# A change to a kernel

A Trainium2 kernel in raw Bass. Each change is traced through the code before it is run; then its result is given, and at the end why.

## The inputs

From the reference program:

~~~python
kernel_name = 'mk_macaron_d1_jaxref_r8_27e66d'
~~~

The reference program's inputs, by name, type and shape:

~~~text
L0_attn_x: float32 [8, 256, 256]
L0_attn_w_q: float32 [256, 256]
L0_attn_w_k: float32 [256, 256]
L0_attn_w_v: float32 [256, 256]
L0_attn_w_o: float32 [256, 256]
L0_attn_gate: float32 [1]
L0_attn_memories: float32 [4, 256, 256]
L0_attn_memory_norms: float32 [4, 256]
L0_ffn_w_gate: float32 [256, 64]
L0_ffn_w_shared_up: float32 [256, 128]
L0_ffn_w_shared_down: float32 [64, 256]
L0_ffn_w_up: float32 [64, 256, 64]
L0_ffn_w_down: float32 [64, 32, 256]
~~~

## The kernel

This version passes the check below. Parts that the changes do not touch are left out, as marked.

~~~python
from contextlib import ExitStack, contextmanager
import concourse.bass as bass
from concourse import mybir
F32 = mybir.dt.float32
BF16 = mybir.dt.bfloat16
U32 = mybir.dt.uint32
ALU = mybir.AluOpType
ACT = mybir.ActivationFunctionType
AX = mybir.AxisListType
P = 128
B, T, C = 8, 256, 256
N = B * T
NT = N // P
CC = C // P
E, H, HS = 64, 32, 64
# ... lines 16 to 25 stand in the diff
MEM = 4
CLIP = 1e-6
UNITS = 12
Q_SLOTS = (0, 0, 1, 1, 0, 2)
K_SLOTS = (0, 1, 0, 1, 2, 0)
STACK = HD * len(Q_SLOTS)
def need(eng, sem, count):
    if not (isinstance(count, int) and count <= 0):
        eng.wait_ge(sem, count)
class Own:
    def __init__(self, eng, sem):
        self.eng, self.sem, self.base, self.n = eng, sem, 0, 0
    def mark(self, ins):
        ins.then_inc(self.sem, 1)
        self.n += 1
    def settle(self):
        self.eng.wait_ge(self.sem, self.base + self.n)
    def link(self, ins):
        self.mark(ins)
        self.settle()
    @contextmanager
    def loop(self, start, end, per):
        total = self.base + self.n
        with self.eng.Fori(start, end) as i:
            self.base, self.n = i * per + (total - start * per), 0
# ... lines 51 to 57 stand in the diff
            return ctx.enter_context(nc.sbuf_tensor(name, shape, dt))
        def sem(name):
            return ctx.enter_context(nc.semaphore(name))
# ... lines 61 to 68 stand in the diff
        wsd = sb("wsd", [HS, C])
        wup = sb("wup", [P, CC, E, 2 * H])
        wdn = sb("wdn", [P, NG, C])
        X = sb("X", [P, NT, C])
        st = sb("st", [P, NT, 6])
        mean = sb("mean", [P, NT])
# ... lines 75 to 81 stand in the diff
        sh1 = sb("sh1", [P, HS])
        sh = sb("sh", [P, 2, HS])
        shT = sb("shT", [HS, 2, P])
        top8 = sb("top8", [P, 8])
# ... lines 86 to 98 stand in the diff
        hbig = [sb(f"hbig{u}", [P, EG * P]) for u in range(2)]
# ... lines 100 to 106 stand in the diff
        gt = sb("gt", [P, 4])
        mean_w = sb("mean_w", [P, P])
        causal = sb("causal", [P, 4, P], BF16)
        xn = sb("xn", [P, 2, C])
        xT2 = sb("xT2", [P, CC, T])
        qT = sb("qT", [P, CC * T])
        kT = sb("kT", [P, CC * T])
        rest = [sb(f"rest{w}", [P, CC * T]) for w in range(2)]
        part = [sb(f"part{w}", [P, 3, CC * T], BF16) for w in range(2)]
# ... lines 116 to 122 stand in the diff
        sigma = [sb(f"sigma{u}", [P, CC, T]) for u in range(2)]
        raw = sb("raw", [P, 2, MEM])
        rawc = sb("rawc", [P, 2, MEM])
        rel = sb("rel", [P, MEM])
# ... lines 127 to 129 left out
        memo = sb("memo", [P, 2, C])
        negmax = [sb(f"negmax{u}", [P, 4]) for u in range(2)]
        Pr = [sb(f"Pr{u}", [P, 512]) for u in range(2)]
        PT = [sb(f"PT{u}", [P, 512]) for u in range(2)]
# ... lines 134 to 153 stand in the diff
            sem("up_psum"), sem("eg_ready"), sem("h_ready"), sem("hT_psum"), sem("hT_ready"))
        y_psum, ya_ready, yb_ready = sem("y_psum"), sem("ya_ready"), sem("yb_ready")
        acc_set = [sem("acc_set0"), sem("acc_set1")]
        acc_done = [sem("acc_done0"), sem("acc_done1")]
        fin_loaded = [sem(f"fin_loaded{c}") for c in range(4)]
        summed, stored = sem("summed"), sem("stored")
        aw_loaded, gate_exp, gate_ready = sem("aw_loaded"), sem("gate_exp"), sem("gate_ready")
        xn2_ready, xT2_psum, xT2_ready = sem("xn2_ready"), sem("xT2_psum"), sem("xT2_ready")
        q_psum, q_ready, k_psum, k_ready, v_psum, v_ready = (
            sem("q_psum"), sem("q_ready"), sem("k_psum"), sem("k_ready"), sem("v_psum"), sem("v_ready"))
        expq_ready, sigma_ready = sem("expq_ready"), sem("sigma_ready")
        pool_own = sem("pool_own")
        thirds_ready, thirds_stored = sem("thirds_ready"), sem("thirds_stored")
        stacked = [sem("stacked0"), sem("stacked1")]
        raw_psum, raw_ready, rel_psum, rel_ready, wm_ready = (
            sem("raw_psum"), sem("raw_ready"), sem("rel_psum"), sem("rel_ready"), sem("wm_ready"))
        mem_psum, mem_used = sem("mem_psum"), sem("mem_used")
        s_psum, max_ready, p_ready, pt_psum, pt_ready, pv_done = (
            sem("s_psum"), sem("max_ready"), sem("p_ready"), sem("pt_psum"), sem("pt_ready"), sem("pv_done"))
        mix_ready, mixT_psum, mixT_ready, wo_psum, wo_used = (
            sem("mix_ready"), sem("mixT_psum"), sem("mixT_ready"), sem("wo_psum"), sem("wo_used"))
# ... lines 175 to 201 stand in the diff
                    for c in range(3):
# ... lines 203 to 229 stand in the diff
                    tiles = slice(4 * c, 4 * c + 4)
                    sp.dma_start(X[:, tiles, :], acc_t[0][:, tiles, :]).then_inc(fin_loaded[c], 16)
                    sp.dma_start(fin[:, tiles, :], acc_t[1][:, tiles, :]).then_inc(fin_loaded[c], 16)
            def stack(b, u):
                for w, (name, slots) in enumerate(((QS, Q_SLOTS), (KS, K_SLOTS))):
                    sp.wait_ge(thirds_ready, 2 * b + w + 1)
                    if u_first(b):
                        pass
                    else:
                        sp.wait_ge(stacked[u], (b - u) * (8 * 2 * len(Q_SLOTS)))
                    for k in range(3):
                        sp.dma_start(thirds[u, w, k].rearrange("(c p) t -> p c t", p=P),
                                     part[w][:, k, :].rearrange("p (c t) -> p c t", c=CC)).then_inc(thirds_stored, 16)
                    sp.wait_ge(thirds_stored, (2 * b + w + 1) * 48)
                    if not u_first(b):
                        sp.wait_ge(s_psum, (b - 1) * UNITS)
                    for s_, k in enumerate(slots):
                        sp.dma_start(name[u][HD * s_:HD * s_ + HD, :, :],
                                     thirds[u, w, k].rearrange("(h d) t -> d h t", d=HD)).then_inc(stacked[u], 16)
            def u_first(b):
                return isinstance(b, int) and b < 2
# ... lines 251 to 256 stand in the diff
                    attention_()
            for c in range(4):
                sp.wait_ge(summed, NT * (layers - 1) + 4 * c + 4)
                tiles = slice(4 * c, 4 * c + 4)
                sp.dma_start(out_t[:, tiles, :], X[:, tiles, :]).then_inc(stored, 16)
            sp.wait_ge(stored, 64)
# ... lines 263 to 269 stand in the diff
                g.memset(V[u][:], 1.0).then_inc(const_ready, 1)
# ... lines 271 to 281 stand in the diff
            pool.wait_ge(pool_own, 1)
            g.affine_select(out=causal[:], in_=causal[:], compare_op=ALU.is_ge, fill=-1e9, base=0,
                            pattern=[[0, 4], [-1, P]], channel_multiplier=1).then_inc(const_ready, 1)
# ... lines 285 to 319 stand in the diff
                    pool.wait_ge(thirds_stored, b * 96 - 48 + 48 * w)
                base = 1 + 8 * b + 4 * w
                g.tensor_copy(part[w][:, 0, :], src[:]).then_inc(pool_own, 1)
                pool.wait_ge(pool_own, base + 1)
                g.tensor_tensor(rest[w][:], src[:], part[w][:, 0, :], ALU.subtract).then_inc(pool_own, 1)
                pool.wait_ge(pool_own, base + 2)
                g.tensor_copy(part[w][:, 1, :], rest[w][:]).then_inc(pool_own, 1)
                pool.wait_ge(pool_own, base + 3)
                g.tensor_tensor(rest[w][:], rest[w][:], part[w][:, 1, :], ALU.subtract).then_inc(pool_own, 1)
                pool.wait_ge(pool_own, base + 4)
                g.tensor_copy(part[w][:, 2, :], rest[w][:]).then_inc(thirds_ready, 1)
            def attention_():
                pool.wait_ge(var_ready, 2)
                g.tensor_tensor(rstd[:], ve[:], minus_half[:], ALU.pow).then_inc(rstd_ready, 1)
# ... lines 334 to 336 left out
            for f in range(layers):
                moe(f)
                if attention and f == 0:
                    attention_()
        @block.scalar
        def _(act):
            a = nc.scalar
# ... lines 344 to 349 stand in the diff
                    s = 2 * i + u + NT * f
                    act.wait_ge(proj_ready, s + 1)
                    a.activation(en[:, u, :], bank[2 + u][:, HS:2 * HS + E], ACT.Exp, scale=-1.0).then_inc(e_ready, 1)
                def copy_shT(i, u):
                    s = 2 * i + u + NT * f
                    act.wait_ge(shT_psum, s + 1)
                    a.activation(shT[:, u, :], bank[5][0:HS, 0:P], ACT.Copy).then_inc(shT_ready, 1)
                def step(i, u, last=False):
# ... lines 358 to 363 left out
                with act.Fori(0, HALF - 1) as i:
                    step(i, 0)
                    step(i, 1)
# ... lines 367 to 372 stand in the diff
                    act.wait_ge(hT_psum, 2 * i + u + NG * f + 1)
                    a.activation(hT[u][:], bank[4][:], ACT.Copy).then_inc(hT_ready, 1)
                def exp_up(i, u):
                    act.wait_ge(up_psum, 2 * i + u + NG * f + 1)
                    v = bank[2 + u][:, 0:EG * 2 * H].rearrange("p (e h) -> p e h", e=EG)
                    a.activation(eg[u][:], v[:, :, 0:H], ACT.Exp, scale=-1.0).then_inc(eg_ready, 1)
                def copy_y(i, u):
                    act.wait_ge(y_psum, 2 * i + u + NG * f + 1)
                    if not (isinstance(i, int) and i == 0):
                        act.wait_ge(acc_done[0], i * 64 + (32 * u - 48 + ADDS * f))
                        act.wait_ge(acc_done[1], i * 64 + (32 * u - 48 + ADDS * f))
                    a.activation(ysb[u][:, 0:2, :], bank[5][:].rearrange("p (e c) -> p e c", e=2), ACT.Copy)\
                     .then_inc(ya_ready, 1)
# ... lines 386 to 411 left out
            def copy_qT(b, u):
# ... lines 413 to 415 left out
                a.activation(qT[:], bank[6][:], ACT.Copy).then_inc(q_ready, 1)
                act.wait_ge(q_ready, b + 1)
                a.activation(sigma[u][:].rearrange("p c t -> p (c t)"), qT[:], ACT.Exp).then_inc(expq_ready, 1)
            def copy_kT(b):
                act.wait_ge(k_psum, b + 1)
                need(act, thirds_ready, 2 * b)
                a.activation(kT[:], bank[6][:], ACT.Copy, scale=HD ** -0.5).then_inc(k_ready, 1)
            def copy_xT2(b):
                act.wait_ge(xT2_psum, b + 1)
                a.activation(xT2[:].rearrange("p c t -> p (c t)"), bank[7][:], ACT.Copy).then_inc(xT2_ready, 1)
# ... lines 426 to 429 left out
            def body(b, u, first=False, last=False):
                for n in range(UNITS):
# ... lines 432 to 439 left out
                    if n == 3 and not first:
                        act.wait_ge(mixT_psum, b)
                        a.activation(mixT[:].rearrange("p c t -> p (c t)"), bank[7][:], ACT.Copy).then_inc(mixT_ready, 1)
# ... lines 443 to 447 left out
            def attention_():
# ... lines 449 to 460 left out
                a.activation(mixT[:].rearrange("p c t -> p (c t)"), bank[7][:], ACT.Copy).then_inc(mixT_ready, 1)
            for f in range(layers):
                moe(f)
                if attention and f == 0:
                    attention_()
        @block.vector
        def _(dve):
            v = nc.vector
            own = Own(dve, dve_own)
            def stats(t):
                own.mark(v.bn_stats(st[:, t, :], X[:, t, :]))
            def variance():
                own.settle()
                own.mark(v.tensor_tensor(mean[:], st[:, :, 1], st[:, :, 4], ALU.add))
                own.mark(v.tensor_tensor(dev[:], st[:, :, 1], st[:, :, 4], ALU.subtract))
                own.link(v.tensor_tensor(ve[:], st[:, :, 2], st[:, :, 5], ALU.add))
                own.mark(v.tensor_scalar(mean[:], mean[:], 0.5, None, ALU.mult))
                own.mark(v.tensor_scalar(ve[:], ve[:], 1.0 / C, LN_EPS, ALU.mult, ALU.add))
                own.link(v.scalar_tensor_tensor(dev[:], dev[:], 0.25, dev[:], ALU.mult, ALU.mult))
# ... lines 480 to 499 stand in the diff
                    dve.wait_ge(e_ready, s + 1)
                    own.link(v.tensor_scalar_add(sg[:, u, 0:HS + E], en[:, u, :], 1.0))
                    own.link(v.reciprocal(sg[:, u, 0:HS + E], sg[:, u, 0:HS + E]))
                    own.mark(v.tensor_tensor(sh1[:], proj[:, HS:2 * HS], sg[:, u, 0:HS], ALU.mult))
                    own.link(v.max(top8[:], sg[:, u, HS:HS + E]))
                    v.tensor_tensor(sh[:, u, :], proj[:, 0:HS], sh1[:], ALU.mult).then_inc(sh_ready, 1)
                    own.mark(v.reduce_sum(ssum[:, 0:1], top8[:, 0:TOPK], AX.X))
                    own.link(v.memset(top8[:, TOPK:8], -1.0))
                    own.mark(v.reciprocal(ssum[:, 1:2], ssum[:, 0:1]))
                    own.link(v.match_replace(rep[:], top8[:], sg[:, u, HS:], -1.0))
# ... lines 510 to 570 stand in the diff
                def copy_y(i, u):
                    dve.wait_ge(y_psum, 2 * i + u + NG * f + 1)
                    if not (isinstance(i, int) and i == 0):
                        dve.wait_ge(acc_done[0], i * 64 + (32 * u - 32 + ADDS * f))
                        dve.wait_ge(acc_done[1], i * 64 + (32 * u - 32 + ADDS * f))
                    v.tensor_copy(ysb[u][:, 2:4, :], bank[6][:].rearrange("p (e c) -> p e c", e=2)).then_inc(yb_ready, 1)
# ... lines 577 to 585 left out
                with own.loop(1, NG // 2 - 1, 14) as i:
                    estep(i, 0)
                    estep(i, 1)
                estep(NG // 2 - 1, 0)
                estep(NG // 2 - 1, 1, last=True)
                for c in range(4):
                    dve.wait_ge(fin_loaded[c], 32 * (f + 1))
                    with own.loop(4 * c, 4 * c + 4, 1 if f + 1 < layers else 0) as t:
                        v.tensor_tensor(X[:, t, :], X[:, t, :], fin[:, t, :], ALU.add).then_inc(summed, 1)
                        if f + 1 < layers:
                            dve.wait_ge(summed, NT * f + t + 1)
# ... lines 597 to 614 left out
            def sigmas(b, u):
# ... lines 616 to 618 left out
                v.scalar_tensor_tensor(flat, qT[:], 0.0, flat, ALU.max, ALU.add).then_inc(sigma_ready, 1)
# ... lines 620 to 622 left out
            def rels(b):
                dve.wait_ge(rel_psum, b + 1)
                own.link(v.tensor_copy(rel[:], bank[6][:, 16:16 + MEM]))
                v.tensor_reduce(wsc[:, 0:1], rel[:], AX.X, ALU.max, negate=True).then_inc(rel_ready, 1)
# ... lines 627 to 651 left out
            def finalise(b):
# ... lines 653 to 664 left out
                v.tensor_tensor(mix[:], mix[:], memo[:], ALU.add).then_inc(mix_ready, 1)
            def residual(b):
                dve.wait_ge(wo_psum, b + 1)
                x2 = X[:, bass.ds(2 * b, 2), :]
                v.tensor_tensor(x2, x2, bank[7][:].rearrange("p (t c) -> p t c", t=2), ALU.add).then_inc(wo_used, 1)
# ... lines 670 to 694 left out
            def attention_():
                dve.wait_ge(gate_exp, 1)
                own.link(v.tensor_scalar_add(gt[:, 1:2], gt[:, 1:2], 1.0))
                own.link(v.reciprocal(gt[:, 2:3], gt[:, 1:2]))
                own.link(v.tensor_scalar(gt[:, 3:4], gt[:, 2:3], -1.0, 1.0, ALU.mult, ALU.add))
# ... lines 700 to 703 left out
                with own.loop(0, B // 2 - 1, 2 * 19) as i:
# ... lines 705 to 711 left out
            for f in range(layers):
                moe(f)
                if attention and f == 0:
                    attention_()
# ... lines 716 to 729 stand in the diff
                        last = m.matmul(bank[2 + u][:, 0:2 * HS + E], xT[:, u, P * c:P * c + P], wtok[:, c, :],
# ... lines 731 to 743 stand in the diff
                    pe.wait_ge(shT_ready, s + 1)
                    m.matmul(bank[6 + u][:, 0:C], shT[:, u, :], wsd[:], start=True, stop=True).then_inc(shd_psum, 1)
                project(0, 0)
                project(0, 1)
                turn(0, 0)
                shared_down(0, 0)
                with pe.Fori(0, HALF - 1) as i:
                    project(i + 1, 0)
                    turn(i, 1)
                    shared_down(i, 1)
                    project(i + 1, 1)
                    turn(i + 1, 0)
# ... lines 756 to 766 stand in the diff
                        last.then_inc(sem_, 1)
                def up(i, u):
                    gi = 2 * i + u
                    pe.wait_ge(xd0_ready, gi + NG * f + 1)
                    pe.wait_ge(xd1_ready, gi + NG * f + 1)
                    for e in range(EG):
                        for c in range(CC):
                            last = m.matmul(bank[2 + u][:, 2 * H * e:2 * H * e + 2 * H], xdT[u][:, c, P * e:P * e + P],
                                            wup[:, c, EG * gi + e, :], start=(c == 0), stop=(c == CC - 1))
                    last.then_inc(up_psum, 1)
                def turn_hidden(i, u):
                    pe.wait_ge(h_ready, 2 * i + u + NG * f + 1)
                    for e in range(EG):
                        last = m.transpose(bank[4][:, P * e:P * e + P], hbig[u][:, P * e:P * e + P], ident[:])
                    last.then_inc(hT_psum, 1)
                def down(i, u):
                    gi = 2 * i + u
                    pe.wait_ge(hT_ready, gi + NG * f + 1)
                    if f or not isinstance(i, int) or i > 0 or u > 0:
                        pe.wait_ge(ya_ready, gi + NG * f)
                        pe.wait_ge(yb_ready, gi + NG * f)
                    for e in range(EG):
                        last = m.matmul(bank[5 + e // 2][:, C * (e % 2):C * (e % 2) + C], hT[u][:, P * e:P * e + P],
                                        wdn[:, gi, :], start=True, stop=True)
                    last.then_inc(y_psum, 1)
                def estep(i, u, last=False):
                    if not last:
                        turn_rows(i + u, 1 - u)
                    turn_hidden(i, u)
# ... lines 796 to 801 stand in the diff
                with pe.Fori(0, NG // 2 - 1) as i:
                    estep(i, 1)
                    estep(i + 1, 0)
                estep(NG // 2 - 1, 1, last=True)
            def scores(b, u, n):
# ... lines 807 to 813 left out
                for i, h in enumerate(heads):
                    m.matmul(out_[:, w * i:w * i + w], QS[u][:, h, q0:q0 + P], KS[u][:, h, 0:w],
                             start=(i == 0), stop=False, skip_group_check=True)
                diag = out_[:].rearrange("p (h t) -> p h t", t=w)[:, :, w - P:w]
                m.matmul(diag, identb[:], causal[:, 0:len(heads), :], start=False, stop=True,
# ... lines 819 to 906 left out
            def body(b, u, first=False, last=False):
                for n in range(UNITS):
# ... lines 909 to 924 left out
                    if n >= 2:
                        values(b, u, n - 2)
                    elif not first:
# ... lines 928 to 934 stand in the diff
                v_job(0)
                body(0, 0, first=True)
                with pe.Fori(0, B // 2 - 1) as i:
# ... lines 938 to 945 left out
            for f in range(layers):
                moe(f)
                if attention and f == 0:
                    attention_()
def kernel(L0_attn_x, L0_attn_w_q, L0_attn_w_k, L0_attn_w_v, L0_attn_w_o, L0_attn_gate, L0_attn_memories,
# ... lines 951 to 956 left out
    arrays = {
        "x": np.asarray(L0_attn_x).reshape(N, C),
        "w_tok": chunked(np.concatenate([np.asarray(L0_ffn_w_shared_up), np.asarray(L0_ffn_w_gate)], axis=1)),
        "w_shared_down": np.asarray(L0_ffn_w_shared_down),
        "w_up": np.asarray(L0_ffn_w_up).reshape(E, CC, P, 2 * H).transpose(2, 1, 0, 3),
        "w_down": np.asarray(L0_ffn_w_down).reshape(NG, P, C).transpose(1, 0, 2),
        "w_q": chunked(np.asarray(L0_attn_w_q).T),
        "w_k": chunked(np.asarray(L0_attn_w_k).T),
        "w_v": chunked(np.asarray(L0_attn_w_v).T),
        "w_o": chunked(np.asarray(L0_attn_w_o).T),
        "memories": chunked(np.asarray(L0_attn_memories).transpose(1, 0, 2).reshape(C, MEM * C)),
        "norms": chunked(np.asarray(L0_attn_memory_norms).T),
        "gate": np.asarray(L0_attn_gate).reshape(1, 1),
    }
    arrays = {k: np.ascontiguousarray(a) for k, a in arrays.items()}
# ... lines 972 to 980 stand in the diff
~~~

## The check

Each version is built for the chip and then run in the instruction-level simulator with its race detector on. The run must end, and the outputs must be finite and agree with the reference within bounds. A version can fail by a data race, a semaphore race, a deadlock, NaN or inf, wrong values, a read of memory that it has not written, or a refusal by the build. The simulator fills memory that was never written with NaN and refuses most reads of bytes that still belong to an earlier tile.

## Change 1, to the kernel above

~~~diff
--- before.py
+++ after.py
@@ -16,10 +16,12 @@
 TOPK, CAP = 6, 128
 EG = 4
 NG = E // EG
-ROW = C + E
+META = E + 1
+ROW = C + META
+SLOTS = E * CAP
+TABLE = SLOTS + TOPK * N
+DUMP = N + P
 HALF = NT // 2
-KEY0 = 2 * N
-DUMP = N + P
 LN_EPS = 1e-5
 NHEAD = 16
 HD = C // NHEAD
@@ -51,7 +53,7 @@
             yield i
             assert self.n == per, (self.n, per)
         self.base, self.n = total + (end - start) * per, 0
-def program(nc, x_in, w_tok, w_shared_down, w_up, w_down, w_q, w_k, w_v, w_o, memories, norms, gate, thirds, out, xn_rows, acc, layers=2, attention=True):
+def program(nc, x_in, w_tok, w_shared_down, w_up, w_down, w_q, w_k, w_v, w_o, memories, norms, gate, thirds, out, table, acc, layers=2, attention=True):
     ctx = ExitStack()
     with ctx:
         def sb(name, shape, dt=F32):
@@ -61,8 +63,11 @@
         bank = [ctx.enter_context(nc.psum_tensor(f"bank{i}", [P, 512], F32)) for i in range(8)]
         ident = sb("ident", [P, P])
         identb = sb("identb", [P, P], BF16)
-        keybase = sb("keybase", [P, HALF * P])
-        dump_row = sb("dump_row", [P, 1])
+        before = sb("before", [P, P], BF16)
+        ones = sb("ones", [P, P], BF16)
+        expert_no = sb("expert_no", [P, E])
+        slot_end = sb("slot_end", [P, E])
+        over_row = sb("over_row", [P, NT * TOPK])
         zrow = sb("zrow", [P, ROW])
         minus_half = sb("minus_half", [P, NT])
         wtok = sb("wtok", [P, CC, 2 * HS + E])
@@ -75,7 +80,7 @@
         dev = sb("dev", [P, NT])
         ve = sb("ve", [P, NT])
         rstd = sb("rstd", [P, NT])
-        xnw = sb("xnw", [P, 2, ROW])
+        rows = sb("rows", [P, NT, ROW])
         xT = sb("xT", [P, 2, CC * P])
         en = sb("en", [P, 2, HS + E])
         sg = sb("sg", [P, 2, HS + E + 2])
@@ -86,13 +91,16 @@
         rep = sb("rep", [P, E + 2])
         ssum = sb("ssum", [P, 3])
         mask = sb("mask", [P, 2, E], BF16)
-        K1 = sb("K1", [P, HALF * P])
-        L1 = sb("L1", [P, CAP])
-        K2 = sb("K2", [E, 2 * CAP])
-        L2 = sb("L2", [E, CAP])
-        ikey = sb("ikey", [P, E])
+        chosen = sb("chosen", [P, E], BF16)
+        end_of = sb("end_of", [P, 2, E])
+        fits = sb("fits", [P, E])
+        key = sb("key", [P, E])
+        key8 = sb("key8", [P, 8])
+        over = sb("over", [P, TOPK])
+        slot = sb("slot", [P, NT, TOPK], U32)
         IDX = sb("IDX", [P, E], U32)
         xg = [sb(f"xg{u}", [P, EG, ROW]) for u in range(2)]
+        meta = [sb(f"meta{u}", [P, EG, META]) for u in range(2)]
         xdT_both = sb("xdT", [P, 2, CC, EG * P])
         xdT = [xdT_both[:, u] for u in range(2)]
         eg = [sb(f"eg{u}", [P, EG, H]) for u in range(2)]
@@ -100,7 +108,7 @@
         hT = [sb(f"hT{u}", [P, EG * P]) for u in range(2)]
         ysb_both = sb("ysb", [P, 2, EG, C])
         ysb = [ysb_both[:, u] for u in range(2)]
-        fin = sb("fin", [P, NT, C])
+        fin = rows[:].rearrange("p t c -> p (t c)")[:, 0:NT * C].rearrange("p (t c) -> p t c", c=C)
         wq, wk, wv, wo = (sb(n, [P, CC, C]) for n in ("wq", "wk", "wv", "wo"))
         mems = sb("mems", [P, CC, MEM * C])
         nrm = sb("nrm", [P, CC, MEM])
@@ -116,7 +124,7 @@
         def stacks(ap, count):
             flat = ap.bitcast(BF16).rearrange("p (u h t) -> p u h t", u=count, h=NHEAD)
             return [flat[0:STACK, u] for u in range(count)]
-        QS = stacks(fin[:].rearrange("p t c -> p (t c)"), 2)
+        QS = stacks(rows[:].rearrange("p t c -> p (t c)")[:, 0:NT * C], 2)
         KS = stacks(ysb_both[:].rearrange("p u e c -> p (u e c)"), 1) + \
             stacks(xdT_both[:].rearrange("p u c s -> p (u c s)"), 1)
         V = [sb(f"V{u}", [P, 2, NHEAD, HD + 1]) for u in range(2)]
@@ -134,20 +142,19 @@
         rl = sb("rl", [P, 2, NHEAD])
         mix = sb("mix", [P, 2, C])
         mixT = sb("mixT", [P, CC, T])
-        x_loaded, w_loaded = sem("x_loaded"), sem("w_loaded")
+        x_loaded, tok_loaded, w_loaded = sem("x_loaded"), sem("tok_loaded"), sem("w_loaded")
         const_set, const_ready = sem("const_set"), sem("const_ready")
         dve_own = sem("dve_own")
         var_ready, rstd_ready = sem("var_ready"), sem("rstd_ready")
         xn_ready, xT_psum, xT_ready, proj_ready, e_ready = (
             sem("xn_ready"), sem("xT_psum"), sem("xT_ready"), sem("proj_ready"), sem("e_ready"))
-        sh_ready, mask_ready, wrow_ready = sem("sh_ready"), sem("mask_ready"), sem("wrow_ready")
-        maskT_psum, keys_done, shT_psum, shT_ready = (
-            sem("maskT_psum"), sem("keys_done"), sem("shT_psum"), sem("shT_ready"))
+        sh_ready, mask_ready, weights_ready = sem("sh_ready"), sem("mask_ready"), sem("weights_ready")
+        empty_set, table_set, ids_set = sem("empty_set"), sem("table_set"), sem("ids_set")
+        chosen_ready, slot_psum, slot_ready, shT_psum, shT_ready = (
+            sem("chosen_ready"), sem("slot_psum"), sem("slot_ready"), sem("shT_psum"), sem("shT_ready"))
         shd_psum, x_shared = sem("shd_psum"), sem("x_shared")
-        row_stored = [sem("row_stored0"), sem("row_stored1")]
-        lists_ready, listsT_psum, idx_ready = (
-            sem("lists_ready"), sem("listsT_psum"), sem("idx_ready"))
-        gathered = [sem("gathered0"), sem("gathered1")]
+        row_ready, dispatched, meta_ready, idx_ready = sem("row_ready"), sem("dispatched"), sem("meta_ready"), sem("idx_ready")
+        slots_loaded = [sem("slots_loaded0"), sem("slots_loaded1")]
         t0_psum, t1_psum, xd0_ready, xd1_ready = (
             sem("t0_psum"), sem("t1_psum"), sem("xd0_ready"), sem("xd1_ready"))
         up_psum, eg_ready, h_ready, hT_psum, hT_ready = (
@@ -175,27 +182,25 @@
         ZPARTS = NT // 4 + 1
         INIT = [16 * NT, 16 * ZPARTS]
         ADDS = 16 * E // 2
-        def tile_of(i, u):
-            return i + HALF * u
         block = ctx.enter_context(nc.Block())
         @block.sync
         def _(sp):
             x_t = x_in.rearrange("(t p) c -> p t c", p=P)
             out_t = out.rearrange("(t p) c -> p t c", p=P)
-            rows_t = xn_rows[0:N, :].rearrange("(t p) c -> p t c", p=P)
+            slots_t = table[0:SLOTS, :].rearrange("(e p) c -> p e c", p=P)
+            empty = zrow[:].rearrange("p (o c) -> p o c", o=1)
             acc_t = [a[0:N, :].rearrange("(t p) c -> p t c", p=P) for a in acc]
             sp.dma_start(X[:], x_t).then_inc(x_loaded, 16)
-            sp.dma_start(wtok[:], w_tok).then_inc(w_loaded, 16)
-            sp.dma_start(wsd[:], w_shared_down).then_inc(w_loaded, 16)
+            sp.dma_start(wtok[:], w_tok).then_inc(tok_loaded, 16)
+            sp.dma_start(wsd[:], w_shared_down).then_inc(tok_loaded, 16)
+            sp.wait_ge(empty_set, 2)
+            for c in range(8):
+                sp.dma_start(slots_t[:, 8 * c:8 * c + 8, :], empty.to_broadcast([P, 8, ROW])).then_inc(table_set, 16)
             sp.dma_start(wup[:], w_up).then_inc(w_loaded, 16)
             sp.dma_start(wdn[:], w_down).then_inc(w_loaded, 16)
             for w, src in ((wq, w_q), (wk, w_k), (wv, w_v), (wo, w_o), (mems, memories), (nrm, norms)):
                 sp.dma_start(w[:], src).then_inc(aw_loaded, 16)
             sp.dma_start(gt[:, 0:1], gate.to_broadcast([P, 1])).then_inc(aw_loaded, 16)
-            sp.wait_ge(const_set, 1)
-            for u in range(2):
-                sp.dma_start(xn_rows[N + 64 * u:N + 64 * u + 64, :], zrow[64 * u:64 * u + 64, :])\
-                  .then_inc(row_stored[u], 16)
             def moe(f):
                 if f:
                     sp.wait_ge(fin_loaded[3], 32)
@@ -203,27 +208,23 @@
                         sp.wait_ge(fin_loaded[c], 32)
                 zeros = zrow[:, 0:C].rearrange("p (o c) -> p o c", o=1)
                 for c in range(ZPARTS):
-                    rows = acc[1][4 * P * c:min(4 * P * (c + 1), DUMP), :].rearrange("(t p) c -> p t c", p=P)
-                    sp.dma_start(rows, zeros.to_broadcast(list(rows.shape))).then_inc(acc_set[1], 16)
+                    part_ = acc[1][4 * P * c:min(4 * P * (c + 1), DUMP), :].rearrange("(t p) c -> p t c", p=P)
+                    sp.dma_start(part_, zeros.to_broadcast(list(part_.shape))).then_inc(acc_set[1], 16)
                 if not f:
                     sp.dma_start(acc[0][N:DUMP, :], zrow[:, 0:C]).then_inc(w_loaded, 16)
-                def store_rows(i, u):
-                    s = 2 * i + u + NT * f
-                    sp.wait_ge(wrow_ready, s + 1)
-                    sp.dma_start(rows_t[:, tile_of(i, u), :], xnw[:, u, :]).then_inc(row_stored[u], 16)
-                def store_x(i, u):
-                    s = 2 * i + u + NT * f
-                    sp.wait_ge(x_shared, s + 1)
-                    sp.dma_start(acc_t[0][:, tile_of(i, u), :], X[:, tile_of(i, u), :]).then_inc(acc_set[0], 16)
-                store_rows(0, 0)
-                with sp.Fori(0, HALF - 1) as i:
-                    store_rows(i, 1)
-                    store_x(i, 0)
-                    store_rows(i + 1, 0)
-                    store_x(i, 1)
-                store_rows(HALF - 1, 1)
-                store_x(HALF - 1, 0)
-                store_x(HALF - 1, 1)
+                with sp.Fori(0, NT) as t:
+                    sp.wait_ge(x_shared, t + NT * f + 1)
+                    sp.dma_start(acc_t[0][:, bass.ds(t, 1), :], X[:, bass.ds(t, 1), :]).then_inc(acc_set[0], 16)
+                def load_group(i, u):
+                    sp.dma_start(xg[u][:], slots_t[:, bass.ds(EG * (2 * i + u), EG), :]).then_inc(slots_loaded[u], 16)
+                sp.wait_ge(dispatched, 16 * TOPK * NT * (f + 1))
+                load_group(0, 0)
+                load_group(0, 1)
+                with sp.Fori(1, NG // 2) as i:
+                    for u in range(2):
+                        sp.wait_ge(t1_psum, 2 * i + (u - 1 + NG * f))
+                        sp.wait_ge(meta_ready, 2 * i + (u - 1 + NG * f))
+                        load_group(i, u)
                 for r in range(2):
                     sp.wait_ge(acc_done[r], ADDS * (f + 1))
                 for c in range(4):
@@ -251,6 +252,10 @@
             def attention_():
                 for b in range(B):
                     stack(b, b % 2)
+                    if b == 1:
+                        for c in range(8):
+                            sp.dma_start(slots_t[:, 8 * c:8 * c + 8, C:],
+                                         empty[:, :, C:].to_broadcast([P, 8, META])).then_inc(table_set, 16)
             for f in range(layers):
                 moe(f)
                 if attention and f == 0:
@@ -263,7 +268,9 @@
         @block.gpsimd
         def _(pool):
             g = nc.gpsimd
-            g.memset(zrow[:], 0.0).then_inc(const_set, 1)
+            g.memset(zrow[:, 0:ROW - 1], 0.0).then_inc(empty_set, 1)
+            g.iota(zrow[:, ROW - 1:ROW], [[0, 1]], base=N, channel_multiplier=1,
+                   allow_small_or_imprecise_dtypes=True).then_inc(empty_set, 1)
             g.memset(causal[:], 0.0).then_inc(pool_own, 1)
             g.memset(mean_w[:], 1.0 / T).then_inc(const_ready, 1)
             for u in range(2):
@@ -271,11 +278,16 @@
             for m in (ident, identb, hbig[0], hbig[1]):
                 g.memset(m[:], 0.0).then_inc(const_set, 1)
             g.memset(minus_half[:], -0.5).then_inc(const_set, 1)
-            g.iota(keybase[:], [[-1, HALF * P]], base=KEY0, channel_multiplier=0,
+            g.memset(before[:], 1.0).then_inc(const_set, 1)
+            g.memset(ones[:], 1.0).then_inc(const_set, 1)
+            for m, step, base in ((expert_no, 1, 0), (slot_end, CAP, CAP)):
+                g.iota(m[:], [[step, E]], base=base, channel_multiplier=0,
+                       allow_small_or_imprecise_dtypes=True).then_inc(const_set, 1)
+            g.iota(over_row[:], [[P, NT * TOPK]], base=SLOTS + 1, channel_multiplier=1,
                    allow_small_or_imprecise_dtypes=True).then_inc(const_set, 1)
-            g.iota(dump_row[:], [[0, 1]], base=N, channel_multiplier=1,
-                   allow_small_or_imprecise_dtypes=True).then_inc(const_set, 1)
-            pool.wait_ge(const_set, 8)
+            pool.wait_ge(const_set, 10)
+            g.affine_select(out=before[:], in_=before[:], compare_op=ALU.is_gt, fill=0.0, base=0,
+                            pattern=[[1, P]], channel_multiplier=-1).then_inc(const_ready, 1)
             for m in (ident, identb):
                 g.affine_select(out=m[:], in_=m[:], compare_op=ALU.not_equal, fill=1.0, base=0,
                                 pattern=[[-1, P]], channel_multiplier=1).then_inc(const_ready, 1)
@@ -285,35 +297,34 @@
             def moe(f):
                 pool.wait_ge(var_ready, 2 * f + 1)
                 g.tensor_tensor(rstd[:], ve[:], minus_half[:], ALU.pow).then_inc(rstd_ready, 1)
-                pool.wait_ge(idx_ready, f + 1)
-                for u in range(2):
-                    pool.wait_ge(row_stored[u], 16 * (1 + HALF * (f + 1)))
+                g.iota(rows[:, :, ROW - 1], [[P, NT]], base=0, channel_multiplier=1,
+                       allow_small_or_imprecise_dtypes=True).then_inc(ids_set, 1)
+                pool.wait_ge(ids_set, f + 1)
+                pool.wait_ge(table_set, 128 * (f + 1))
+                for t in range(NT):
+                    pool.wait_ge(row_ready, t + 1 + NT * f)
+                    pool.wait_ge(weights_ready, t + 1 + NT * f)
+                    pool.wait_ge(slot_ready, t + 1 + NT * f)
+                    for k in range(TOPK):
+                        g.indirect_dma_start(out=table[:, :],
+                                             out_offset=bass.IndirectOffsetOnAxis(slot[:, t, k:k + 1], 0),
+                                             in_=rows[:, t, :], in_offset=None).then_inc(dispatched, 16)
                 for r in range(2):
                     pool.wait_ge(acc_set[r], INIT[r] * (f + 1))
-                def gather(gi, e):
-                    g.indirect_dma_start(out=xg[gi % 2][:, e, :], out_offset=None, in_=xn_rows[:, :],
-                                         in_offset=bass.IndirectOffsetOnAxis(IDX[:, EG * gi + e:EG * gi + e + 1], 0))\
-                     .then_inc(gathered[gi % 2], 16)
-                def scatter(gi, e):
-                    r = e % 2
-                    if e == 0:
-                        pool.wait_ge(ya_ready, gi + NG * f + 1)
-                    if e == 2:
-                        pool.wait_ge(yb_ready, gi + NG * f + 1)
-                    if 2 * gi + e // 2 > 0:
-                        pool.wait_ge(acc_done[r], (2 * gi + e // 2) * 16 + ADDS * f)
-                    g.indirect_dma_start(out=acc[r][:, :],
-                                         out_offset=bass.IndirectOffsetOnAxis(IDX[:, EG * gi + e:EG * gi + e + 1], 0),
-                                         in_=ysb[gi % 2][:, e, :], in_offset=None, compute_op=ALU.add)\
-                     .then_inc(acc_done[r], 16)
-                for gi in range(NG + 2):
-                    if 2 <= gi < NG:
-                        pool.wait_ge(h_ready, gi - 1 + NG * f)
+                for gi in range(NG):
                     for e in range(EG):
-                        if gi < NG:
-                            gather(gi, e)
-                        if gi >= 2:
-                            scatter(gi - 2, e)
+                        r = e % 2
+                        if e == 0:
+                            pool.wait_ge(idx_ready, gi + NG * f + 1)
+                            pool.wait_ge(ya_ready, gi + NG * f + 1)
+                        if e == 2:
+                            pool.wait_ge(yb_ready, gi + NG * f + 1)
+                        if 2 * gi + e // 2 > 0:
+                            pool.wait_ge(acc_done[r], (2 * gi + e // 2) * 16 + ADDS * f)
+                        g.indirect_dma_start(out=acc[r][:, :],
+                                             out_offset=bass.IndirectOffsetOnAxis(IDX[:, EG * gi + e:EG * gi + e + 1], 0),
+                                             in_=ysb[gi % 2][:, e, :], in_offset=None, compute_op=ALU.add)\
+                         .then_inc(acc_done[r], 16)
             def thirds_of(src, ready, w, b):
                 pool.wait_ge(ready, b + 1)
                 if not (isinstance(b, int) and b == 0):
@@ -344,6 +355,9 @@
             def moe(f):
                 def copy_xT(i, u):
                     s = 2 * i + u + NT * f
+                    act.wait_ge(xn_ready, s + 1)
+                    a.activation(rows[:, bass.ds(2 * i + u, 1), 0:C].rearrange("p o c -> p (o c)"), xn[:, u, :], ACT.Copy)\
+                     .then_inc(row_ready, 1)
                     act.wait_ge(xT_psum, s + 1)
                     a.activation(xT[:, u, :], bank[u][:, 0:CC * P], ACT.Copy).then_inc(xT_ready, 1)
                 def exp_gates(i, u):
@@ -367,6 +381,10 @@
                 step(HALF - 1, 0)
                 step(HALF - 1, 1, last=True)
                 def copy_xd(i, u):
+                    act.wait_ge(slots_loaded[u], i * 16 + 16 * (NG // 2 * f + 1))
+                    if not (isinstance(i, int) and 2 * i + u < 2 and not f):
+                        act.wait_ge(h_ready, 2 * i + u + NG * f - 1)
+                    a.activation(meta[u][:], xg[u][:, :, C:ROW], ACT.Copy).then_inc(meta_ready, 1)
                     act.wait_ge(t0_psum, 2 * i + u + NG * f + 1)
                     a.activation(xdT[u][:, 0, :], bank[0][:], ACT.Copy).then_inc(xd0_ready, 1)
                 def copy_hT(i, u):
@@ -480,20 +498,21 @@
                 v.tensor_tensor(ve[:], ve[:], dev[:], ALU.add).then_inc(var_ready, 1)
             own.mark(v.memset(sg[:, 0, HS + E:], -1.0))
             own.mark(v.memset(sg[:, 1, HS + E:], -1.0))
-            dve.wait_ge(const_set, 8)
-            own.mark(v.tensor_scalar_add(keybase[E:P, :], keybase[E:P, :], -float(HALF * P)))
+            dve.wait_ge(const_set, 10)
             dve.wait_ge(x_loaded, 16)
             with own.loop(0, NT, 1) as t:
                 stats(t)
             variance()
             def moe(f):
                 dve.wait_ge(rstd_ready, 2 * f + 1 if attention else f + 1)
+                v.tensor_copy(chosen[:], expert_no[:]).then_inc(chosen_ready, 1)
                 def normalise(i, u):
-                    s = 2 * i + u + NT * f
-                    t = tile_of(i, u)
-                    dve.wait_ge(row_stored[u], 16 * (1 + HALF * f) + i * 16)
-                    v.tensor_scalar(xnw[:, u, 0:C], X[:, t, :], mean[:, bass.ds(t, 1)], rstd[:, bass.ds(t, 1)],
-                                    ALU.subtract, ALU.mult).then_inc(xn_ready, 1)
+                    t = 2 * i + u
+                    if f or not (isinstance(i, int) and i == 0):
+                        dve.wait_ge(xT_psum, t + NT * f - 1)
+                        dve.wait_ge(row_ready, t + NT * f - 1)
+                    v.tensor_scalar(xn[:, u, :], X[:, bass.ds(t, 1), :].rearrange("p o c -> p (o c)"), mean[:, bass.ds(t, 1)],
+                                    rstd[:, bass.ds(t, 1)], ALU.subtract, ALU.mult).then_inc(xn_ready, 1)
                 def route(i, u):
                     s = 2 * i + u + NT * f
                     proj = bank[2 + u]
@@ -510,61 +529,62 @@
                     v.tensor_tensor(mask[:, u, :], rep[:, 0:E], sg[:, u, HS:HS + E], ALU.is_lt).then_inc(mask_ready, 1)
                     own.link(v.tensor_scalar(ssum[:, 2:3], ssum[:, 1:2], 0.5, None, ALU.mult))
                     dve.wait_ge(mask_ready, s + 1)
-                    v.scalar_tensor_tensor(xnw[:, u, C:ROW], sg[:, u, HS:HS + E], ssum[:, 2:3], mask[:, u, :],
-                                           ALU.mult, ALU.mult).then_inc(wrow_ready, 1)
-                def collect(i, u):
-                    s = 2 * i + u + NT * f
-                    t = tile_of(i, u)
-                    q = slice(64 * u, 64 * u + 64)
-                    dve.wait_ge(maskT_psum, s + 1)
-                    v.tensor_tensor(K1[q, bass.ds(P * i, P)], bank[4][q, 0:P], keybase[q, bass.ds(P * i, P)], ALU.mult)\
-                     .then_inc(keys_done, 1)
-                    dve.wait_ge(shd_psum, s + 1)
-                    v.scalar_tensor_tensor(X[:, t, :], bank[6 + u][:, 0:C], 0.5, X[:, t, :], ALU.mult, ALU.add)\
+                    own.mark(v.tensor_tensor(end_of[:, u, :], slot_end[:], mask[:, u, :], ALU.mult))
+                    v.scalar_tensor_tensor(rows[:, bass.ds(2 * i + u, 1), C:C + E].rearrange("p o c -> p (o c)"),
+                                           sg[:, u, HS:HS + E], ssum[:, 2:3], mask[:, u, :],
+                                           ALU.mult, ALU.mult).then_inc(weights_ready, 1)
+                def place(i, u):
+                    t = 2 * i + u
+                    s = t + NT * f
+                    at = bank[4][:, 0:E]
+                    dve.wait_ge(slot_psum, s + 1)
+                    own.link(v.tensor_tensor(fits[:], at, end_of[:, u, :], ALU.is_lt))
+                    own.link(v.scalar_tensor_tensor(key[:], at, 1.0, fits[:], ALU.add, ALU.mult))
+                    v.tensor_tensor(chosen[:], chosen[:], mask[:, u, :], ALU.add).then_inc(chosen_ready, 1)
+                    own.link(v.max(key8[:], key[:]))
+                    own.link(v.scalar_tensor_tensor(over[:], key8[:, 0:TOPK], 0.0, over_row[:, bass.ds(TOPK * t, TOPK)],
+                                                    ALU.is_equal, ALU.mult))
+                    v.scalar_tensor_tensor(slot[:, bass.ds(t, 1), :].rearrange("p o k -> p (o k)"), key8[:, 0:TOPK], -1.0,
+                                           over[:], ALU.add, ALU.add).then_inc(slot_ready, 1)
+                def add_shared(i, u):
+                    t = 2 * i + u
+                    x = X[:, bass.ds(t, 1), :].rearrange("p o c -> p (o c)")
+                    dve.wait_ge(shd_psum, t + NT * f + 1)
+                    v.scalar_tensor_tensor(x, bank[6 + u][:, 0:C], 0.5, x, ALU.mult, ALU.add)\
                      .then_inc(x_shared, 1)
                 normalise(0, 0)
                 normalise(0, 1)
                 route(0, 0)
-                with own.loop(0, HALF - 1, 18) as i:
+                with own.loop(0, HALF - 1, 28) as i:
                     normalise(i + 1, 0)
                     route(i, 1)
-                    collect(i, 0)
+                    place(i, 0)
+                    add_shared(i, 0)
                     normalise(i + 1, 1)
                     route(i + 1, 0)
-                    collect(i, 1)
+                    place(i, 1)
+                    add_shared(i, 1)
                 route(HALF - 1, 1)
-                collect(HALF - 1, 0)
-                collect(HALF - 1, 1)
-                dve.wait_ge(keys_done, NT * (f + 1))
-                def top_keys(lists, keys):
-                    for r in range(CAP // 8):
-                        own.link(v.max(lists[:, 8 * r:8 * r + 8], keys[:]))
-                        own.link(v.match_replace(keys[:], lists[:, 8 * r:8 * r + 8], keys[:], 0.0))
-                top_keys(L1, K1)
-                own.mark(v.tensor_copy(K2[:, 0:CAP], L1[0:E, :]))
-                own.link(v.tensor_copy(K2[:, CAP:], L1[E:P, :]))
-                top_keys(L2, K2)
-                v.tensor_copy(ssum[0:1, 0:1], L2[0:1, 0:1]).then_inc(lists_ready, 1)
-                dve.wait_ge(listsT_psum, f + 1)
-                own.link(v.tensor_scalar(ikey[:], bank[7][:, 256:256 + E], -1.0, float(KEY0), ALU.mult, ALU.add))
-                v.tensor_scalar(IDX[:], ikey[:], dump_row[:, 0:1], None, ALU.min).then_inc(idx_ready, 1)
+                place(HALF - 1, 0)
+                add_shared(HALF - 1, 0)
+                place(HALF - 1, 1)
+                add_shared(HALF - 1, 1)
                 def copy_xd(i, u):
                     dve.wait_ge(t1_psum, 2 * i + u + NG * f + 1)
                     v.tensor_copy(xdT[u][:, 1, :], bank[1][:]).then_inc(xd1_ready, 1)
                 def hidden(i, u):
                     gi = 2 * i + u
+                    dve.wait_ge(meta_ready, gi + NG * f + 1)
+                    v.tensor_copy(IDX[:, bass.ds(EG * gi, EG)], meta[u][:, :, META - 1]).then_inc(idx_ready, 1)
                     up = bank[2 + u][:, 0:EG * 2 * H].rearrange("p (e h) -> p e h", e=EG)
                     dve.wait_ge(eg_ready, gi + NG * f + 1)
                     own.link(v.tensor_scalar_add(eg[u][:], eg[u][:], 1.0))
                     own.link(v.reciprocal(eg[u][:], eg[u][:]))
                     own.link(v.tensor_tensor(eg[u][:], up[:, :, 0:H], eg[u][:], ALU.mult))
                     own.link(v.tensor_tensor(eg[u][:], up[:, :, H:], eg[u][:], ALU.mult))
-                    w = xg[u][:].rearrange("p e c -> p (e c)")[:, bass.ds(EG * gi + C, EG, ROW + 1)]
-                    w = w.rearrange("p (e o) -> p e o", o=1).to_broadcast([P, EG, H])
-                    diag = hbig[u][:].rearrange("p (e q) -> p e q", e=EG)
                     for e in range(EG):
                         last = v.tensor_scalar(hbig[u][:, e * P + e * H:e * P + e * H + H], eg[u][:, e, :],
-                                               xg[u][:, e, bass.ds(EG * gi + C + e, 1)], None, ALU.mult)
+                                               meta[u][:, e, bass.ds(EG * gi + e, 1)], None, ALU.mult)
                         if e < EG - 1:
                             own.mark(last)
                     last.then_inc(h_ready, 1)
@@ -716,14 +736,14 @@
         @block.tensor
         def _(pe):
             m = nc.tensor
-            pe.wait_ge(const_ready, 2)
-            pe.wait_ge(w_loaded, 80)
+            pe.wait_ge(const_ready, 7)
+            pe.wait_ge(tok_loaded, 32)
             def moe(f):
                 def project(i, u):
                     s = 2 * i + u + NT * f
                     pe.wait_ge(xn_ready, s + 1)
                     for c in range(CC):
-                        last = m.transpose(bank[u][:, P * c:P * c + P], xnw[:, u, P * c:P * c + P], ident[:])
+                        last = m.transpose(bank[u][:, P * c:P * c + P], xn[:, u, P * c:P * c + P], ident[:])
                     last.then_inc(xT_psum, 1)
                     pe.wait_ge(xT_ready, s + 1)
                     for c in range(CC):
@@ -731,13 +751,14 @@
                                         start=(c == 0), stop=(c == CC - 1))
                     last.then_inc(proj_ready, 1)
                 def turn(i, u):
-                    s = 2 * i + u + NT * f
-                    q = slice(64 * u, 64 * u + 64)
+                    t = 2 * i + u
+                    s = t + NT * f
                     pe.wait_ge(sh_ready, s + 1)
                     pe.wait_ge(mask_ready, s + 1)
-                    if f or not isinstance(i, int) or i > 0 or u > 0:
-                        pe.wait_ge(keys_done, s)
-                    m.matmul(bank[4][q, 0:P], mask[:, u, :], identb[:], start=True, stop=True).then_inc(maskT_psum, 1)
+                    pe.wait_ge(chosen_ready, t + ((NT + 1) * f + 1))
+                    m.matmul(bank[4][:, 0:E], ones[:], chosen[:], start=True, stop=False)
+                    m.matmul(bank[4][:, 0:E], before[:], mask[:, u, :], start=False, stop=True)\
+                     .then_inc(slot_psum, 1)
                     m.transpose(bank[5][0:HS, 0:P], sh[:, u, :], ident[:]).then_inc(shT_psum, 1)
                 def shared_down(i, u):
                     s = 2 * i + u + NT * f
@@ -756,11 +777,9 @@
                     shared_down(i + 1, 0)
                 turn(HALF - 1, 1)
                 shared_down(HALF - 1, 1)
-                pe.wait_ge(lists_ready, f + 1)
-                m.transpose(bank[7][:, 256:256 + E], L2[:], ident[0:E, 0:E]).then_inc(listsT_psum, 1)
                 def turn_rows(i, u):
                     gi = 2 * i + u
-                    pe.wait_ge(gathered[u], 64 * (NG // 2 * f + 1) + i * 64)
+                    pe.wait_ge(slots_loaded[u], i * 16 + 16 * (NG // 2 * f + 1))
                     for c, sem_ in enumerate((t0_psum, t1_psum)):
                         for e in range(EG):
                             last = m.transpose(bank[c][:, P * e:P * e + P], xg[u][:, e, P * c:P * c + P], ident[:])
@@ -796,6 +815,7 @@
                     if not last:
                         up(i + u, 1 - u)
                     down(i, u)
+                pe.wait_ge(w_loaded, 48)
                 turn_rows(0, 0)
                 up(0, 0)
                 estep(0, 0)
@@ -928,7 +948,6 @@
                         values(b - 1, 1 - u, n + UNITS - 2)
             def attention_():
                 pe.wait_ge(aw_loaded, 112)
-                pe.wait_ge(const_ready, 6)
                 turn_x(0)
                 q_job(0)
                 k_job(0)
@@ -972,9 +991,9 @@
     nc = bacc.Bacc("TRN2", target_bir_lowering=False, num_devices=1)
     args = [nc.dram_tensor(k, a.shape, F32, kind="ExternalInput").ap() for k, a in arrays.items()]
     out = nc.dram_tensor("out", (N, C), F32, kind="ExternalOutput").ap()
-    xn_rows = nc.dram_tensor("xn_rows", (DUMP, ROW), F32, kind="Internal").ap()
+    table = nc.dram_tensor("table", (TABLE, ROW), F32, kind="Internal").ap()
     acc = [nc.dram_tensor(f"acc{r}", (DUMP, C), F32, kind="Internal").ap() for r in range(2)]
     thirds = nc.dram_tensor("thirds", (2, 2, 3, C, T), BF16, kind="Internal").ap()
-    program(nc, *args, thirds, out, xn_rows, acc)
+    program(nc, *args, thirds, out, table, acc)
     r = run_bass_kernel_spmd(nc, [arrays], core_ids=[0])
     return r.results[0]["out"].reshape(B, T, C)
~~~

### Trace

1. Hunks in order.
- Constants: META=65, ROW=321, SLOTS=8192, TABLE=20480, DUMP=2176; KEY0 goes.
- Buffers: before, ones, expert_no, slot_end, over_row, rows, chosen, end_of, fits, key, key8, over, slot, meta come; keybase, dump_row, xnw, K1, L1, K2, L2, ikey go. fin and QS become views of rows.
- Semaphores: tok_loaded, empty_set, table_set, ids_set, chosen_ready, slot_psum, slot_ready, row_ready, weights_ready, dispatched, meta_ready, slots_loaded come; row_stored, keys_done, lists_ready, listsT_psum, gathered and others go.
- SP: table filled, x tiles stored, groups loaded, META reset at b == 1.
- Pool: constants, iota of ids, 96 indirect row writes per layer, scatter without gathers.
- ACT: copies xn to rows, and xg's tail to meta.
- DVE: normalise into xn, end_of, place, add_shared, IDX per group.
- PE: two matmuls into bank[4]; the list transpose goes; waits change.

2. Setup counts. const_set: ident, identb, two hbig, minus_half, before, ones, expert_no, slot_end, over_row make 10, as waited. const_ready: mean_w 1, two V 3, before 4, ident and identb 6, causal 7, so PE's `wait_ge(const_ready, 7)` needs all. Pool waits const_set 10 ahead of the selects, so ones is also covered for PE. tok_loaded 32 is two loads. w_loaded is wup, wdn and acc[0]'s tail, 48. empty_set 2 covers both parts of zrow.

3. Slot arithmetic. `chosen` starts as expert_no on every partition; ones times it sums to 128e. before[k,m] is 1 for m > k, so the second matmul adds the earlier tokens of the tile. chosen reaches at most 63+16=79, exact in bf16. at = 128e + rank; end_of = 128(e+1)·mask; `is_lt` gives chosen and within capacity. An unchosen expert 0 gives 0 < 0, false. key = at+1; a zero key gives -1 + SLOTS + 1 + p + 128(6t+k), at most 8192+12287 = 20479, in bounds and unique.

4. Does chosen race? turn(t) waits chosen_ready ≥ t+1+17f, meaning the start copy and t updates; a layer makes 17. place(t) waits slot_psum ≥ t+1, so PE has read chosen and mask before DVE rewrites them. It also follows that the former update has completed before DVE reads chosen again. bank[4] is rewritten by turn(t) only after place(t-1)'s update, issued after fits and key were settled.

5. own count: route had 9 marks (18/2) and gains end_of, 10; place has fits, key, max, over, 4. Two of each make 28, as stated. end_of is only marked, yet a later route or place `link` settles it before its read: place(7,1) comes after place(7,0)'s links. hidden keeps 4 links and 3 marks, 14 for two.

6. Phase order, first trips. PE: turn(0,0) needs chosen_ready 1, from the start copy. project(1,0) needs xn_ready 3; normalise(1,0) waits xT_psum ≥ 1 and row_ready ≥ 1, both from tile 0. turn(0,1) needs chosen_ready 2 from place(0,0), which waits slot_psum 1. Middle: t=8 waits 7 of each, tile 6 released. Last: turn(7,1) waits 16, from place(7,0), issued after route(7,1). ACT's new xn_ready wait precedes the xT_psum wait it already had, so it adds no cycle.

7. The lists_ready wait is gone. Can down(0,0) overwrite bank[6] while add_shared reads it? turn_rows(0,0) waits slots_loaded; SP issues that load after a Fori waiting x_shared up to 16(f+1). Every add_shared is finished, banks 6 and 7 alike. The load also follows `dispatched`, which follows slot_ready for all tiles, hence the reads of banks 2, 3 and 4.

8. keys_done also paced shared_down: bank[6+u] at t needs add_shared(t-2) read. turn(t) now waits the update in place(t-1), issued on DVE after add_shared(t-2). The Trainium skill's VectorE page calls the queue strict FIFO, with a next op starting after the pipe drains, and several settled links lie between. The pacing holds.

9. rows as fin and QS. Layer 0: ACT fills 0:256, DVE 256:320, iota 320; Pool waits row_ready, weights_ready, slot_ready and its own ids_set, so all 321 columns are written. fin is loaded after SP waited for dispatched and acc_done. In layer 1 the iota waits var_ready 3; the attention tail that raises it is left out, but the variance needs the last residual, after PE has used QS.

10. Table. Eight fills give 128; Pool waits 128(f+1); the reset at b == 1 brings 256, on META columns, after layer 0's loads completed through acc_done. Unfilled slots in layer 1 keep finite x with zero weights and id N+p, a distinct dump row. Could the 96 dispatches race, since nothing orders one with another? The slots are distinct: rank separates the tokens of an expert and over_row separates overflows. The DMA page warns of repeated destination indices within one indirect DMA. Whether the detector looks at indices or at the whole `table[:, :]` is not printed; bytes actually written do not overlap.

11. Group loads. load_group(i,u) waits t1_psum and meta_ready ≥ gi-1+16f, so both readers of group gi-2 are done. slots_loaded[u] reaches 16(i+1)+128f, with one load outstanding per semaphore. meta[u] is rewritten after h_ready ≥ gi-1, group gi-2; for f=1, gi=0 that is 15. At gi=2, exp_up(0) precedes on ACT, so h_ready 1 arrives. IDX is read by Pool after idx_ready gi+1. acc_done waits are (2gi+e//2)·16, matching one earlier add per half.

12. Operands. `bank[4]` is the single PSUM input of each place op; PE operands are both bf16; U32 output from fp32 was used for IDX before. rows[..., 0:C] with a size-one dim merged has stride 321 against 256; whether rearrange admits it cannot be seen, though a size-one dim carries no step.

13. Space: added 20544 rows, 2080 meta and about 3.0 KB of small buffers, near 25.7 KB; removed 16384+4096+4096+2560 and small ones, 29.4 KB. Usage shrinks.

14. Weighing. No printed line shows a missing wait, wrong count or out-of-range index. The riskiest new access is the unordered set of indirect writes to table, closed by unique slots from `ALU.is_lt` and over_row, with SP's `wait_ge(dispatched, ...)` before reading. A detector that takes whole tables, or a refused view, remains possible; a pass is the forecast.

Verdict before the run: it passes the check (chance of passing: 76 in 100).

### Result

The version passed the check.

## Why change 1 passed

A near version failed with a semaphore race:

~~~text
SemaphoreRace: PE (I-4638) waits for semaphore $101 w_loaded >= 32, which can be met by SP (I-53) (incremented it to 16), SP (I-54) (incremented it to 32) and also by SP (I-64) (incremented it to 48), SP (I-65) (incremented it to 64): on hardware the wait may pass after either.
~~~

From that version to this one (the hunks that bear on the fault; 3 others are left out):

~~~diff
--- before.py
+++ after.py
@@ -143,5 +143,5 @@
         mix = sb("mix", [P, 2, C])
         mixT = sb("mixT", [P, CC, T])
-        x_loaded, w_loaded = sem("x_loaded"), sem("w_loaded")
+        x_loaded, tok_loaded, w_loaded = sem("x_loaded"), sem("tok_loaded"), sem("w_loaded")
         const_set, const_ready = sem("const_set"), sem("const_ready")
         dve_own = sem("dve_own")
@@ -192,6 +192,6 @@
             acc_t = [a[0:N, :].rearrange("(t p) c -> p t c", p=P) for a in acc]
             sp.dma_start(X[:], x_t).then_inc(x_loaded, 16)
-            sp.dma_start(wtok[:], w_tok).then_inc(w_loaded, 16)
-            sp.dma_start(wsd[:], w_shared_down).then_inc(w_loaded, 16)
+            sp.dma_start(wtok[:], w_tok).then_inc(tok_loaded, 16)
+            sp.dma_start(wsd[:], w_shared_down).then_inc(tok_loaded, 16)
             sp.wait_ge(empty_set, 2)
             for c in range(8):
@@ -738,5 +738,5 @@
             m = nc.tensor
             pe.wait_ge(const_ready, 7)
-            pe.wait_ge(w_loaded, 32)
+            pe.wait_ge(tok_loaded, 32)
             def moe(f):
                 def project(i, u):
@@ -816,5 +816,5 @@
                         up(i + u, 1 - u)
                     down(i, u)
-                pe.wait_ge(w_loaded, 80)
+                pe.wait_ge(w_loaded, 48)
                 turn_rows(0, 0)
                 up(0, 0)
~~~

The change most easily breaks where PE's opening wait is narrowed. The kernel before it used `pe.wait_ge(w_loaded, 80)`, the total of five DMAs, so no subset could meet it. PE now starts after `wtok` and `wsd` alone, while `wup` and `wdn` are also queued.

The near version kept all of them on `w_loaded` and waited for 32. Its message names the pair: I-53 and I-54 bring the count to 16 and 32, and I-64 and I-65 (by order, likely `wup` and `wdn`) can also meet the wait. The count would not say which loads had landed.

This version puts `wtok` and `wsd` on `tok_loaded`, which nothing else printed increments, so `pe.wait_ge(tok_loaded, 32)` is its full total. The later `pe.wait_ge(w_loaded, 48)` is again a full total: `wup`, `wdn` and the tail of `acc[0]`, 16 each.

The rule comes from the message, and the DMA page agrees: engines finish independently, so a later DMA's partial increments can fill an earlier count. The page's advice is a semaphore per in-flight slot; two loads sharing `tok_loaded` are safe because the wait needs both in full. Chip behaviour of either version: not run.

The trace in hindsight. Step 2 decided it: it counted `tok_loaded` 32 and `w_loaded` 48 as full totals, though it did not ask whether other increments could meet the wait. Step 14 put the main risk on the table writes instead.

One sentence of step 8 is false, though its order of `add_shared` and `place` agrees with the printed lines: "The Trainium skill's VectorE page calls the queue strict FIFO, with a next op starting after the pipe drains". Strict FIFO is stated on the TensorE and PSUM pages, and the VectorE page adds that a next op that is not held starts earlier.

Steps 9 and 11 rested partly on left-out lines: the attention tail, and ACT's order of `exp_up` before `copy_xd`. The pass settles, for the checker, step 10's doubt about the dispatches and step 12's about the merged size-one dimension.

To carry over. When a wait for all loads on a semaphore is narrowed to the first few, check that the remaining loads no longer increment that semaphore, or are ordered after the wait or after the loads it counts; a count that is the full total of its own semaphore needs no such order.
